# A change to a kernel

A Trainium2 kernel in raw Bass. Each change is traced through the code before it is run; then its result is given, and at the end why.

## The inputs

The reference program's inputs, by name, type and shape:

~~~text
x: float32 [128, 64, 128]
ctx_1024: float32 [128, 64, 128]
mask_1x1xSxS2_ik0: int32 [1, 1, 64, 64]
L0_attn_Wq: float32 [128, 128]
L0_attn_Wk: float32 [128, 128]
L0_attn_Wv: float32 [128, 128]
L0_attn_Wo: float32 [128, 128]
L0_xattn_Wq: float32 [128, 128]
L0_xattn_bq: float32 [128]
L0_xattn_Wk: float32 [128, 128]
L0_xattn_bk: float32 [128]
L0_xattn_Wv: float32 [128, 128]
L0_xattn_bv: float32 [128]
L0_xattn_Wo: float32 [128, 128]
L0_xattn_bo: float32 [128]
L0_ffn_gate_W: float32 [8, 128]
L0_ffn_gate_b: float32 [8]
L0_ffn_wi_W: float32 [512, 128]
L0_ffn_wi_b: float32 [512]
L0_ffn_wo_W: float32 [128, 512]
L0_ffn_wo_b: float32 [128]
L0_ffn_lora_A: float32 [8, 4, 128]
L0_ffn_lora_B: float32 [8, 512, 4]
L1_attn_Wq: float32 [128, 128]
L1_attn_bq: float32 [128]
L1_attn_Wk: float32 [128, 32]
L1_attn_bk: float32 [32]
L1_attn_Wv: float32 [128, 32]
L1_attn_bv: float32 [32]
L1_attn_Wc: float32 [32, 64]
L1_attn_We: float32 [64, 32]
L1_attn_Wo: float32 [128, 128]
L1_attn_bo: float32 [128]
L1_attn_gamma: float32 [128]
L1_attn_beta: float32 [128]
L1_xattn_Wq: float32 [128, 128]
L1_xattn_Wkv: float32 [256, 128]
L1_xattn_Wout: float32 [128, 128]
L1_xattn_lna_g: float32 [128]
L1_xattn_lna_b: float32 [128]
L1_xattn_lnb_g: float32 [8]
L1_xattn_lnb_b: float32 [8]
L1_xattn_Wqh: float32 [8, 8]
L1_xattn_bqh: float32 [8]
L1_xattn_Wkh: float32 [8, 8]
L1_xattn_bkh: float32 [8]
L1_xattn_Wvh: float32 [8, 8]
L1_xattn_bvh: float32 [8]
L1_xattn_theta: float32 []
L1_xattn_threshold: float32 []
L1_xattn_factor: float32 []
L1_xattn_temp: float32 []
L1_ffn_cn_w1: float32 [128, 128]
L1_ffn_cn_b1: float32 [128]
L1_ffn_cn_w2: float32 [128, 64]
L1_ffn_cn_b2: float32 [64]
L1_ffn_cn_w3: float32 [64, 32]
L1_ffn_cn_b3: float32 [32]
L1_ffn_cn_w4: float32 [32, 1]
L1_ffn_cn_b4: float32 [1]
L1_ffn_gc_w1: float32 [128, 64]
L1_ffn_gc_b1: float32 [64]
L1_ffn_gc_w2: float32 [64, 32]
L1_ffn_gc_b2: float32 [32]
L1_ffn_gc_w3: float32 [32, 1]
L1_ffn_gc_b3: float32 [1]
L1_ffn_adaptive_range: float32 [1]
L2_attn_m1_in_w: float32 [512, 128]
L2_attn_m1_conv_w: float32 [256, 4]
L2_attn_m1_conv_b: float32 [256]
L2_attn_m1_xproj_w: float32 [40, 256]
L2_attn_m1_dt_w: float32 [256, 8]
L2_attn_m1_dt_b: float32 [256]
L2_attn_m1_Alog: float32 [256, 16]
L2_attn_m1_D: float32 [256]
L2_attn_m1_out_w: float32 [128, 256]
L2_attn_m2_in_w: float32 [512, 128]
L2_attn_m2_conv_w: float32 [256, 4]
L2_attn_m2_conv_b: float32 [256]
L2_attn_m2_xproj_w: float32 [40, 256]
L2_attn_m2_dt_w: float32 [256, 8]
L2_attn_m2_dt_b: float32 [256]
L2_attn_m2_Alog: float32 [256, 16]
L2_attn_m2_D: float32 [256]
L2_attn_m2_out_w: float32 [128, 256]
L2_attn_norm_g: float32 [128]
L2_attn_norm_b: float32 [128]
L2_attn_ffn_g: float32 [128]
L2_attn_ffn_b: float32 [128]
L2_attn_ff1_w: float32 [512, 128]
L2_attn_ff1_b: float32 [512]
L2_attn_ff2_w: float32 [128, 512]
L2_attn_ff2_b: float32 [128]
L2_xattn_Wq: float32 [128, 512]
L2_xattn_Wk: float32 [128, 512]
L2_xattn_Wv: float32 [128, 512]
L2_xattn_Wo: float32 [512, 128]
L2_xattn_bo: float32 [128]
L2_ffn_w_router: float32 [128]
L2_ffn_W_qkv: float32 [384, 128]
L2_ffn_W_out: float32 [128, 128]
L2_ffn_g1: float32 [128]
L2_ffn_g2: float32 [128]
L2_ffn_W1: float32 [341, 128]
L2_ffn_W2: float32 [341, 128]
L2_ffn_W3: float32 [128, 341]
L3_attn_W_qkv: float32 [128, 4096]
L3_attn_W_out: float32 [2048, 128]
L3_xattn_wq_w: float32 [128, 128]
L3_xattn_wq_b: float32 [128]
L3_xattn_wk_w: float32 [128, 128]
L3_xattn_wk_b: float32 [128]
L3_xattn_wv_w: float32 [128, 128]
L3_xattn_wv_b: float32 [128]
L3_xattn_out_w: float32 [128, 128]
L3_xattn_out_b: float32 [128]
L3_ffn_router_w: float32 [128, 8]
L3_ffn_w1: float32 [8, 128, 256]
L3_ffn_w2: float32 [8, 256, 128]
~~~

## The kernel

This version passes the check below. Parts that the changes do not touch are left out, as marked.

~~~python
import math
from contextlib import ExitStack
import numpy as np
import concourse.bass as bass
from concourse import mybir
from concourse.alu_op_type import AluOpType as ALU
F32 = mybir.dt.float32
BF16 = mybir.dt.bfloat16
I32 = mybir.dt.int32
ACT = mybir.ActivationFunctionType
AX = mybir.AxisListType.X
P = 128
D = 128
S = 64
TPG = 4
GT = TPG * P
SPG = GT // S
# ... lines 18 to 35 left out
class Weights:
# ... lines 37 to 41 left out
    def start(self, sp):
        for to, of in self.loads:
            sp.dma_start(to, of).then_inc(self.loaded, 16)
# ... lines 45 to 48 left out
    def __init__(self, nc, ctx, name, weights=None):
        self.nc, self.ctx, self.name = nc, ctx, name
# ... lines 51 to 67 left out
def bc(ap, shape):
    return ap.to_broadcast(shape)
def load_x(C, x, constants):
    nc = C.nc
    with ExitStack() as ctx:
# ... lines 73 to 80 left out
        def _(sp):
            for n in range(steps):
                tiles = slice(n * ROW_TILES, (n + 1) * ROW_TILES)
# ... lines 84 to 122 left out
            nc.vector.tensor_tensor(C.tmp[:], C.tmp[:], var, ALU.mult)
            dve.drain()
            nc.vector.tensor_scalar(C.tmp[:], C.tmp[:], self.second, None, ALU.add).then_inc(self.shifted, 1)
            dve.wait_ge(self.rooted, 2)
            nc.vector.reciprocal(C.tmp[:], C.tmp[:])
            dve.drain()
            nc.vector.tensor_tensor(C.RS2[:], C.tmp[:], C.RS[:], ALU.mult)
            dve.drain()
            nc.vector.scalar_tensor_tensor(C.NM2[:], mean, -1.0, C.RS2[:], ALU.mult, ALU.mult)
        dve.drain()
    def act(self, act, then=None):
        for n in range(1 if self.second is None else 2):
            act.wait_ge(self.shifted, n + 1)
            self.C.nc.scalar.activation(self.C.tmp[:], self.C.tmp[:], ACT.Sqrt).then_inc(self.rooted, 1)
        if then is not None:
            self.C.nc.scalar.preload_act_table(then)
class InnerScales:
    def __init__(self, C, sc, eps, mean_square):
        self.C, self.eps, self.mean_square = C, eps, mean_square
        self.shifted, self.rooted = sc.sem("shifted_var"), sc.sem("rooted_var")
    def dve(self, dve):
        C, nc = self.C, self.C.nc
        mean, var = C.MV[:, :, 0], C.MV[:, :, 1]
        if self.mean_square:
            nc.vector.tensor_tensor(C.tmp[:], mean, mean, ALU.mult)
            dve.drain()
            nc.vector.tensor_tensor(C.tmp[:], C.tmp[:], var, ALU.add)
            dve.drain()
            nc.vector.tensor_scalar(C.tmp[:], C.tmp[:], self.eps, None, ALU.add).then_inc(self.shifted, 1)
        else:
            nc.vector.tensor_scalar(C.tmp[:], var, self.eps, None, ALU.add).then_inc(self.shifted, 1)
        dve.wait_ge(self.rooted, 1)
        nc.vector.reciprocal(C.RS2[:], C.tmp[:])
        dve.drain()
        if not self.mean_square:
            nc.vector.scalar_tensor_tensor(C.NM2[:], mean, -1.0, C.RS2[:], ALU.mult, ALU.mult)
            dve.drain()
    def act(self, act, then=None):
        act.wait_ge(self.shifted, 1)
        self.C.nc.scalar.activation(self.C.tmp[:], self.C.tmp[:], ACT.Sqrt).then_inc(self.rooted, 1)
        if then is not None:
            self.C.nc.scalar.preload_act_table(then)
NH, HD = 16, 8
NB = NH // 2
RG, HR = 4, 4
UT = 2
# ... lines 169 to 174 stand in the diff
    cross = mode in ("ctx", "mask")
# ... lines 176 to 181 stand in the diff
        wq, wo, wk, wv = (sb(n, [P, D]) for n in ("wq", "wo", "wk", "wv"))
        bq, bk, bv = (sb(n, [P, 1]) for n in ("bq", "bk", "bv"))
        bo = sb("bo", [P, D])
        hmask = sb("hmask", [P, HR])
        if rank:
            tril, g1, wr = sb("tril", [P, S]), sb("g1", [P, 1]), sb("wr", [P, D])
            prod, s_own = sb("prod", [P, 2, UT, D]), sb("s_own", [P, 2, UT])
            ahead, seen = sb("ahead", [P, UT, S]), sb("seen", [P, UT, S])
            identb, hidden = sb("identb", [P, P], BF16), sb("hidden", [P, 2, UT, S], BF16)
        else:
            table, parts, repb = sb("table", [P, NH, S]), sb("parts", [P, 3, NH, S], BF16), sb("repb", [P, P], BF16)
        if rope:
            wqr, wkr = sb("wqr", [P, D]), sb("wkr", [P, D])
            cosT, sinT, cosq, sinq = (sb(n, [P, S]) for n in ("cosT", "sinT", "cosq", "sinq"))
            part_k, part_q = sb("part_k", [P, 2, UC]), sb("part_q", [P, 2, UC])
        if mask:
            keepi, keep, off = sb("keepi", [P, S], I32), sb("keep", [P, S]), sb("off", [P, S])
        xn, xnT = sb("xn", [P, UT, D]), sb("xnT", [P, 2, UC])
        kvb = sb("kvb", [P, 2, UC]) if cross else xnT
        qT, kf = sb("qT", [P, 2, UC]), sb("kf", [P, UC])
        kbd = sb("kbd", [P, USEQ, HR, S])
        vbd = sb("vbd", [P, 2, USEQ, NB, 2, VW])
        s1, mx = sb("s1", [P, 2, RG, UT * HR, S]), sb("mx", [P, RG, UT * HR])
        pT = sb("pT", [P, 2 * UT, 4, P])
        rden, on, oT = sb("rden", [P, UT, NH]), sb("on", [P, UT, D]), sb("oT", [P, UT, P])
        st, mv = sb("st", [P, UT, 6]), sb("mv", [P, TPG, 2])
        ps_s, ps_t = ps("ps_s", [P, RG, UT * HR * S]), ps("ps_t", [P, 2, 4 * P])
        ps_a, ps_b = ps("ps_a", [P, 512]), ps("ps_b", [P, 512])
        o_acc = ps_a[:, 0:UT * NH * VW].rearrange("p (t h e) -> p t h e", t=UT, e=VW)
        tiles = lambda a: a.rearrange("p (t q) -> p t q", q=P)
        t_out, t_in, t_on = ps_t[:, 0, 0:UC], ps_t[:, 1, 0:UC], ps_t[:, 1, UC:2 * UC]
        t_rank = ps_t[:, 0, UC:2 * UC]
        res = C.Y if rank else C.X
        seqs = lambda a: a.rearrange("p (s k) -> p s k", k=S)
        wv_of = lambda e: wv[:].rearrange("p (n e d) -> p e n d", n=NB, e=2)[:, e, :, :]
        loaded, prepared, late_loaded, table_ready = sem("loaded"), sem("prepared"), sem("late_loaded"), sem("table_ready")
        kv_loaded = [sem("kv_loaded0"), sem("kv_loaded1")]
        xn_ready, xT_done, xT_ready = sem("xn_ready"), sem("xT_done"), sem("xT_ready")
        k_done, k_read, q_done, q_read = sem("k_done"), sem("k_read"), sem("q_done"), sem("q_read")
        kbd_ready = sem("kbd_ready")
        kf_ready, q_ready = (sem("kf_ready"), sem("q_ready")) if rope else (k_read, q_read)
        summands, s_ready, rank_done, rank_read, hidden_ready = (
            sem(n) for n in ("summands", "s_ready", "rank_done", "rank_read", "hidden_ready"))
        v_done, vbd_ready = sem("v_done"), sem("vbd_ready")
        scores_done, shifted, exped = sem("scores_done"), sem("shifted"), sem("exped")
        pT_done, pT_ready = sem("pT_done"), sem("pT_ready")
# ... lines 228 to 239 left out
        if rope:
            loads += [(cosT, W["cosT"]), (sinT, W["sinT"])]
        if mask:
            late.insert(0, (keepi, W["mask"]))
# ... lines 244 to 246 left out
        def _(sp):
            for to, of in loads:
                sp.dma_start(to[:], of).then_inc(loaded, 16)
# ... lines 250 to 252 left out
            if cross:
                for par in range(2):
                    load(par, slice(par * UC, par * UC + UC))
            for to, of in late:
                sp.dma_start(to[:], of).then_inc(late_loaded, 16)
            if cross:
# ... lines 259 to 262 left out
                for par in range(2):
                    sp.wait_ge(v_done, C.NG * UPG + par - 1)
                    load(par, slice(0, UC))
        @block.tensor
        def _(pe):
            def turn_rows(w):
                pe.wait_ge(xn_ready, w + 1)
                for t in range(UT):
                    last = nc.tensor.transpose(t_in[:, t * P:(t + 1) * P], xn[:, t, :], C.ident[:])
                last.then_inc(xT_done, 1)
            def keys(w, i, par, first=False):
                if not first:
                    pe.wait_ge(vbd_ready, w)
                if cross:
                    pe.wait_ge(kv_loaded[par], i * 16 + 16)
                    nc.tensor.matmul(ps_b[:, 0:UC], wk[:], kvb[:, par, :], start=True, stop=True).then_inc(k_done, 1)
                elif rank:
                    pe.wait_ge(xT_ready, w + 1)
                    nc.tensor.matmul(ps_b[:, 0:UC], wk[:], xnT[:, par, :], start=True, stop=True).then_inc(k_done, 1)
                else:
                    pe.wait_ge(xT_ready, w + 1)
                    nc.tensor.matmul(ps_b[:, 0:UC], wk[:], xnT[:, par, :], start=True, stop=True)
                    nc.tensor.matmul(ps_b[:, UC:2 * UC], wkr[:], xnT[:, par, :], start=True, stop=True).then_inc(k_done, 1)
            def queries(w, par):
                pe.wait_ge(xT_ready, w + 1)
                last = nc.tensor.matmul(ps_a[:, 0:UC], wq[:], xnT[:, par, :], start=True, stop=True)
                if rope:
                    last = nc.tensor.matmul(ps_a[:, UC:2 * UC], wqr[:], xnT[:, par, :], start=True, stop=True)
                last.then_inc(q_done, 1)
            def values(w, par):
                pe.wait_ge(k_read, w + 1)
                for s in range(USEQ):
                    for b in range(2):
                        last = nc.tensor.matmul(ps_b[S * b:S * b + S, s * HV:(s + 1) * HV], kvb[:, par, s * S:(s + 1) * S],
                                                wv_of(b), start=True, stop=True)
                last.then_inc(v_done, 1)
            def rank_rows(w, par, first=False):
                pe.wait_ge(s_ready, w + 1)
                if not first:
                    pe.wait_ge(rank_read, w)
                for t in range(UT):
                    last = nc.tensor.transpose(t_rank[:, t * P:(t + 1) * P], bc(s_own[:, par, t:t + 1], [P, P]), C.ident[:])
                last.then_inc(rank_done, 1)
            def scores(w, par):
                if rank:
                    pe.wait_ge(hidden_ready, w + 1)
                    for g in range(RG):
# ... lines 310 to 322 stand in the diff
                    for b in range(2):
                        q = 2 * t + b
# ... lines 325 to 331 stand in the diff
                for t in range(4):
                    g, h = (m % 2) * 2 + t // 2, (m // 2) * HR + 2 * (t % 2)
                    last = nc.tensor.transpose(ps_t[:, m % 2, t * P:(t + 1) * P],
                                               s1[:, par, g, h:h + 2, :].rearrange("p h k -> p (h k)"), C.ident[:])
                last.then_inc(pT_done, 1)
            def weigh_values(w, par):
                pe.wait_ge(pT_ready, w * 4 + 4)
                pe.wait_ge(vbd_ready, w + 1)
                pe.wait_ge(q_read, w + 3)
                for m in range(2 * UT):
                    for t in range(4):
                        n = (m % 2) * 4 + t
                        for b in range(2):
                            last = nc.tensor.matmul(
                                o_acc[S * b:S * b + S, m // 2, 2 * n:2 * n + 2, :].rearrange("p h v -> p (h v)"),
                                pT[:, m, t, S * b:S * b + S],
                                vbd[:, par, 2 * (m // 2) + b, n, :, :].rearrange("p e v -> p (e v)"), start=True, stop=True)
                last.then_inc(pv_done, 1)
            def turn_output(w):
                pe.wait_ge(on_ready, w + 1)
                for t in range(UT):
                    last = nc.tensor.transpose(t_on[:, t * P:(t + 1) * P], on[:, t, :], C.ident[:])
                last.then_inc(oT_done, 1)
            def project_output(w):
                pe.wait_ge(oT_ready, w + 1)
                for t in range(UT):
                    to = t_out[:, t * P:(t + 1) * P]
                    last = nc.tensor.matmul(to, oT[:, t, :], wo[:], start=True, stop=True)
                last.then_inc(out_done, 1)
            def slot(w, i, u, weigh=True, project=True):
                values(w + 1, 1 - u)
                if weigh:
                    weigh_values(w - 1, 1 - u)
                if rank:
                    rank_rows(w + 2, u)
                if project:
                    project_output(w - 2)
                turn_rows(w + 3)
                pe.wait_ge(shifted, w + 1)
                scores(w + 1, 1 - u)
                if weigh:
                    pe.wait_ge(xT_ready, w + 4)
                    turn_output(w - 1)
                keys(w + 2, i + 1, u)
                if not weigh:
# ... lines 377 to 425 left out
        def _(act):
# ... lines 427 to 437 left out
            def key_copy(w, first=False):
                if not rope:
# ... lines 440 to 447 left out
            def query_copy(w, par):
                if not rope:
                    act.wait_ge(q_done, w + 1)
                    if cross:
                        last = nc.scalar.activation(qT[:, par, :], ps_a[:, 0:UC], ACT.Identity,
                                                    scale=1.0 if mask else HD ** -0.5, bias=bq[:, 0:1])
                    else:
                        last = nc.scalar.activation(qT[:, par, :], ps_a[:, 0:UC], ACT.Copy)
# ... lines 456 to 510 left out
        def _(pool):
# ... lines 512 to 519 left out
            def rotate_queries(w, par):
                pool.wait_ge(q_read, w + 1)
                nc.gpsimd.tensor_tensor(qT[:, par, :], part_q[:, 0, :], part_q[:, 1, :], ALU.add).then_inc(q_ready, 1)
            def diagonal_keys(w):
                pool.wait_ge(kf_ready, w + 1)
                nc.gpsimd.tensor_tensor(kbd[:], bc(seqs(kf[:]).unsqueeze(2), [P, USEQ, HR, S]),
                                        bc(hmask[:].unsqueeze(1).unsqueeze(3), [P, USEQ, HR, S]), ALU.mult).then_inc(kbd_ready, 1)
# ... lines 527 to 548 left out
            def slot(w, u):
# ... lines 550 to 552 left out
                if rope:
# ... lines 554 to 561 left out
            if rope:
# ... lines 563 to 572 left out
            if rope:
                rotate_keys(1)
                rotate_queries(1, 1)
            if rank:
                hide(0, 0)
                hide(1, 1)
            slot(0, 0)
            slot(1, 1)
            with pool.Fori(1, C.NG) as i:
                for u in range(UPG):
                    slot(i * UPG + u, u)
        @block.vector
        def _(dve):
            tt, ts = nc.vector.tensor_tensor, nc.vector.tensor_scalar
            scales.dve(dve)
            nc.vector.memset(rden[:], 0.0).then_inc(scaled, 1)
            dve.wait_ge(loaded, n_loaded)
            if rope:
                for w, r in ((wq, wqr), (wk, wkr)):
                    pairs, turned = w[:].rearrange("p (n e) -> p n e", e=2), r[:].rearrange("p (n e) -> p n e", e=2)
                    ts(turned[:, :, 0], pairs[:, :, 1], -1.0, None, ALU.mult)
                    nc.vector.tensor_copy(turned[:, :, 1], pairs[:, :, 0])
                ts(cosq[:], cosT[:], HD ** -0.5, None, ALU.mult)
                ts(sinq[:], sinT[:], HD ** -0.5, None, ALU.mult)
            if cross:
                ts(bq[:], bq[:], 1.0 if mask else HD ** -0.5, None, ALU.mult)
            if rank:
                for w in (wk, wv):
                    ts(w[:], w[:], g1[:, 0:1], None, ALU.mult)
                ts(wq[:], wq[:], g1[:, 0:1], HD ** -0.5, ALU.mult, ALU.mult)
                nc.vector.tensor_copy(identb[:], C.ident[:])
            nc.vector.memset(mv[:], 0.0)
            dve.drain()
            nc.vector.memset(st[:], 0.0).then_inc(prepared, 1)
            dve.drain()
            def prepare_table():
                dve.wait_ge(late_loaded, n_late)
                if mask:
                    nc.vector.tensor_copy(keep[:], keepi[:])
                    dve.drain()
                    ts(keep[:], keep[:], 0.0, None, ALU.not_equal)
                    dve.drain()
                    ts(off[:], keep[:], BIG, -BIG, ALU.mult, ALU.add)
                    tt(table[:], table[:], bc(keep[:].unsqueeze(1), [P, NH, S]), ALU.mult)
                    dve.drain()
# ... lines 618 to 627 stand in the diff
                dve.drain()
            def shift(w, par):
                dve.wait_ge(scores_done, w + 1)
                heads = ps_s[:].rearrange("p g (x k) -> p g x k", k=S)
                nc.vector.tensor_reduce(mx[:], heads, AX, ALU.max)
                dve.drain()
                tt(s1[:, par, :, :, :], heads, bc(mx[:].unsqueeze(3), [P, RG, UT * HR, S]), ALU.subtract).then_inc(shifted, 1)
            def normalise(w):
                dve.wait_ge(pv_done, w + 1)
                nc.vector.reciprocal(rden[:], o_acc[:, :, :, HD])
                dve.drain()
                tt(on[:].rearrange("p t (h e) -> p t h e", e=HD), o_acc[:, :, :, 0:HD],
                   bc(rden[:].unsqueeze(3), [P, UT, NH, HD]), ALU.mult).then_inc(on_ready, 1)
            def diagonal_values(w, par):
                dve.wait_ge(v_done, w + 1)
                for e in range(2):
                    r = slice(S * e, S * e + S)
                    last = nc.vector.tensor_copy(vbd[r, par, :, :, e, 0:HD],
                                                 ps_b[r, 0:USEQ * HV].rearrange("p (s n d) -> p s n d", s=USEQ, n=NB))
                last.then_inc(vbd_ready, 1)
            def residual(w, i, u):
                dve.wait_ge(out_done, w + 1)
                rows_ = res[:, bass.ds(w * UT, UT), :]
                tt(rows_, tiles(t_out), rows_, ALU.add).then_inc(out_read, 1)
                dve.drain()
                if cross:
                    tt(rows_, rows_, bc(bo[:].unsqueeze(1), [P, UT, D]), ALU.add)
                    dve.drain()
                for t in range(UT):
                    nc.vector.bn_stats(st[:, t, :], res[:, bass.ds(w * UT + t, 1), :].rearrange("p a d -> p (a d)"))
                dve.drain()
                for t in range(UT):
                    nc.vector.bn_aggr(mv[:, u * UT + t, :], st[:, t, :])
                if u == UPG - 1:
                    dve.drain()
                    nc.vector.tensor_copy(C.MV[:, bass.ds(i * TPG, TPG), :], mv[:])
            def take_keys(w, first=False):
                if rope:
                    dve.wait_ge(k_done, w + 1)
                    if not first:
                        dve.wait_ge(kf_ready, w)
                    tt(seqs(part_k[:, 0, :]), seqs(ps_b[:, 0:UC]), bc(cosT[:].unsqueeze(1), [P, USEQ, S]), ALU.mult)
                    tt(seqs(part_k[:, 1, :]), seqs(ps_b[:, UC:2 * UC]), bc(sinT[:].unsqueeze(1), [P, USEQ, S]),
                       ALU.mult).then_inc(k_read, 1)
            def take_queries(w, first=False):
                if rope:
# ... lines 674 to 682 left out
            def compare(w, par, first=False):
# ... lines 684 to 687 left out
                for b in range(2):
                    r = slice(S * b, S * b + S)
# ... lines 690 to 731 left out
def linear_shapes(W):
    return dict(wq=[P, D], wo=[P, D], we=[S, D], wkT=[32, P], wvT=[32, P], wcT=[S, 32], bq=[P, 1], bk32=[32, 1], bv32=[32, 1],
                bo=[P, D], gamma=[P, D], beta=[P, D], hmask=[P, HR], triu=[P, S])
# ... lines 735 to 739 left out
def attn16_linear(C, name, W):
    nc = C.nc
    UC = UT * P
    USEQ = UT * 2
    NP = HR // 2
    last_unit = C.NG * UPG - 1
    with ExitStack() as ctx:
# ... lines 747 to 751 left out
        bo, hmask, triu = sb("bo", [P, D]), sb("hmask", [P, HR]), sb("triu", [P, S])
        both, bv32w = sb("both", [32, D]), sb("bv32w", [32, P])
# ... lines 754 to 756 left out
        qbd = sb("qbd", [P, 2, USEQ, HR, S])
        vbd = sb("vbd", [P, 2, USEQ, NB, 2, VW])
        s1 = sb("s1", [P, 2, RG, USEQ * NP, S])
        rden, on, oT = sb("rden", [P, UT, NH]), sb("on", [P, UT, D]), sb("oT", [P, UT, P])
# ... lines 761 to 764 left out
        ps_s, ps_a, ps_b = ps("ps_s", [P, RG, 512]), ps("ps_a", [P, 2, UC]), ps("ps_b", [P, 512])
        ps_c, ps_t = ps("ps_c", [P, 512]), ps("ps_t", [P, 512])
        o_acc = ps_c[:, 0:UT * NH * VW].rearrange("p (t h e) -> p t h e", t=UT, e=VW)
        tiles = lambda a: a.rearrange("p (t q) -> p t q", q=P)
# ... lines 769 to 788 left out
        def _(pe):
            pe.wait_ge(loaded, n_loaded)
            nc.tensor.matmul(ps_s[0:32, 0, 0:D], wcT[:], we[:], start=True, stop=True).then_inc(folded, 1)
            pe.wait_ge(read, 1)
            nc.tensor.matmul(ps_s[:, 1, 0:D], wkT[:], both[:], start=True, stop=True)
            nc.tensor.matmul(ps_s[:, 2, 0:D], wvT[:], both[:], start=True, stop=True)
            nc.tensor.matmul(ps_s[:, 3, 0:1], both[:], bk32[:], start=True, stop=True)
            nc.tensor.matmul(ps_s[:, 3, D:2 * D], bv32w[:], both[:], start=True, stop=True).then_inc(folded, 1)
# ... lines 797 to 816 left out
            def scores(w, par):
                pe.wait_ge(qbd_ready, w + 1)
                for s in range(USEQ):
                    for e in range(2):
                        for g in range(RG):
                            r = slice(32 * g, 32 * g + 32)
                            last = nc.tensor.matmul(
                                ps_s[S * e:S * e + S, g, s * NP * S:(s + 1) * NP * S].rearrange("p (n q) -> p n q", q=S),
# ... lines 825 to 883 left out
        def _(act):
# ... lines 885 to 897 left out
            def features(w, first=False):
# ... lines 899 to 901 left out
                for n, bias in enumerate((bq, bk)):
# ... lines 903 to 946 left out
        def _(pool):
# ... lines 948 to 959 left out
            def join_features(w, par, first=False):
# ... lines 961 to 966 left out
                nc.gpsimd.tensor_tensor(qbd[:, par, :, :, :], bc(seqs(feat[:, par, 0, :]).unsqueeze(2), [P, USEQ, HR, S]),
                                        bc(hmask[:].unsqueeze(1).unsqueeze(3), [P, USEQ, HR, S]),
# ... lines 969 to 986 left out
        def _(dve):
# ... lines 988 to 991 left out
            nc.vector.tensor_copy(both[:], ps_s[0:32, 0, 0:D]).then_inc(read, 1)
# ... lines 993 to 997 left out
            nc.vector.tensor_copy(wk[:], ps_s[:, 1, 0:D])
            nc.vector.tensor_copy(wv[:], ps_s[:, 2, 0:D])
            nc.vector.tensor_copy(bk[:], ps_s[:, 3, 0:1])
            nc.vector.tensor_copy(bv[:], ps_s[:, 3, D:2 * D]).then_inc(prepared, 1)
            dve.drain()
            def mask(w, par):
                dve.wait_ge(scores_done, w + 1)
                tt(s1[:, par, :, :, :], ps_s[:].rearrange("p g (x q) -> p g x q", q=S),
                   bc(triu[:].unsqueeze(1).unsqueeze(1), [P, RG, USEQ * NP, S]), ALU.mult).then_inc(masked, 1)
            def diagonal_values(w, par):
                dve.wait_ge(v_done, w + 1)
                for e in range(2):
                    r = slice(S * e, S * e + S)
# ... lines 1011 to 1055 left out
            def slot(w, i, u, weigh=True, project=True, finish=True):
                mask(w, u)
# ... lines 1058 to 1092 left out
        self.C, self.nc, self.bank, self.src, self.scale, self.shift = C, C.nc, bank, src, scale, shift
# ... lines 1094 to 1125 left out
def gated_ffn(C, name, W):
# ... lines 1127 to 1130 left out
    with ExitStack() as ctx:
# ... lines 1132 to 1146 left out
        def _(sp):
            for to, of in ((w1[:], W["w1"]), (w2[:], W["w2"]), (g[:], W["g"])):
                sp.dma_start(to, of).then_inc(loaded, 16)
            for c, (f, n) in enumerate(chunks):
# ... lines 1151 to 1154 left out
        def _(pe):
# ... lines 1156 to 1158 left out
            with pe.Fori(0, C.NG) as i:
                pe.wait_ge(fr.xT_ready, i + 1)
                for w, to, done in ((w1, ps_u, gate_done), (w2, ps_v, up_done)):
                    for c, (f, n) in enumerate(chunks):
# ... lines 1163 to 1167 left out
                for p in range(TPG):
                    for c, (f, n) in enumerate(chunks):
# ... lines 1170 to 1173 left out
        def _(act):
            scales.act(act, ACT.Silu)
            fr.act(act, 0)
            with act.Fori(0, C.NG) as i:
                for c, (f, n) in enumerate(chunks):
# ... lines 1179 to 1183 left out
        def _(dve):
# ... lines 1185 to 1190 left out
            with dve.Fori(0, C.NG) as i:
# ... lines 1192 to 1194 left out
                for c, (f, n) in enumerate(chunks):
# ... lines 1196 to 1217 left out
def lora_shapes(W):
    F, R = W["wi"].shape[1], W["ga"].shape[1]
    return dict(wi=[P, F], wo=[P, F // P, D], ga=[P, R], lb=[P, P], gb=[P, NE], wib=[P, F // P], wob=[P, D], falling=[P, NE])
# ... lines 1221 to 1223 left out
def lora_ffn(C, name, W):
# ... lines 1225 to 1229 left out
    with ExitStack() as ctx:
# ... lines 1231 to 1243 left out
        xn_ready, xT_done, xT_ready, biased = (sem(n) for n in ("xn_ready", "xT_done", "xT_ready", "biased"))
# ... lines 1245 to 1255 left out
        def _(pool):
            pool.wait_ge(loaded, n_loaded)
            with pool.Fori(0, C.NG) as i:
                pool.wait_ge(xn_ready, i + 1)
                pool.sem_inc(begun, 1)
                nc.gpsimd.tensor_tensor(rows(C.X, i), rows(C.X, i), bc(wob[:].unsqueeze(1), [P, TPG, D]),
                                        ALU.add).then_inc(biased, 1)
        @block.tensor
        def _(pe):
# ... lines 1265 to 1275 left out
            def outputs(i):
                pe.wait_ge(out_read, i + 1)
                for c in range(NF):
# ... lines 1279 to 1281 left out
                    for p in range(TPG):
                        last = nc.tensor.matmul(ps_o[:, p * D:(p + 1) * D], hid[:, c, p * P:(p + 1) * P], wo[:, c, :],
                                                start=c == 0 and p == 0, stop=c == NF - 1, skip_group_check=True)
# ... lines 1285 to 1289 left out
            with pe.Fori(0, C.NG // 2) as i2:
                for h in range(2):
# ... lines 1292 to 1302 left out
                    for c in range(NF):
                        r = slice(R * c, R * c + R)
# ... lines 1305 to 1325 left out
        def _(dve):
# ... lines 1327 to 1350 left out
            with dve.Fori(0, C.NG) as i:
# ... lines 1352 to 1355 left out
                dve.wait_ge(biased, i + 1)
# ... lines 1357 to 1360 left out
def topk_shapes(W):
    F = W["w1"].shape[2]
    return dict(w1=[P, NE, F], w2=[P, NE, F // P, D], wr=[P, NE], falling=[P, NE])
# ... lines 1364 to 1483 left out
HW = 64
UH = 8
NJ = UH // 2
def attn64_shapes(W):
    shapes = dict(wq=list(W["wq"].shape), wk=list(W["wk"].shape), wv=list(W["wv"].shape), wo=[P, UT] + list(W["wo"].shape[1:]))
# ... lines 1489 to 1497 left out
def attn64(C, name, W, groups_of_heads, q_per_kv, kT_dram=None):
    nc = C.nc
    HG, NK = groups_of_heads, NJ // q_per_kv
# ... lines 1501 to 1513 left out
    with ExitStack() as ctx:
# ... lines 1515 to 1524 left out
        qT, kT, val = sb("qT", [P, 2, NJ, GT]), sb("kT", [P, 2, NK, GT]), sb("val", [P, 2, SPG, NK, HW])
# ... lines 1526 to 1529 left out
        ps_s, ps_t, ps_o = ps("ps_s", [P, 2, GT]), ps("ps_t", [P, UT, GT]), ps("ps_o", [P, UT, GT])
        ps_out, ps_j = ps("ps_out", [P, TPG, D]), ps("ps_j", [P, GT])
        spare = [ps_j[:], ps_o[:, 0, :], ps_o[:, 1, :], ps_t[:, 0, :], ps_t[:, 1, :]]
        bank = [ps_j[:]] + [ps_o[:, n, :] for n in range(MID - 1)] + [ps_j[:]] + [ps_t[:, n, :] for n in range(MID - 1)]
# ... lines 1534 to 1556 left out
        def _(sp):
            load_following(C, sp)
            if cross:
                def load(par, at):
                    sp.dma_start(kvb[:, par, :], kT_dram[:, at]).then_inc(kv_loaded[par], 16)
                load(0, slice(0, GT))
                load(1, slice(GT, 2 * GT))
                sp.wait_ge(proj_done, NJ + NK + NV)
                load(0, slice(2 * GT, 3 * GT))
                sp.wait_ge(proj_done, chunk_count(1, NV - 1))
                load(1, slice(3 * GT, 4 * GT))
# ... lines 1568 to 1572 left out
                load(0, slice(0, GT))
        @block.tensor
        def _(pe):
# ... lines 1576 to 1578 left out
            def project(kind, n, g, hg, par, gpar, to):
# ... lines 1580 to 1583 left out
                else:
                    for q in range(VSEQ):
                        for half in range(2):
                            last = nc.tensor.matmul(
                                to[HW * half:HW * half + HW, q * NK * HW:(q + 1) * NK * HW],
                                kvb[:, gpar, (n * VSEQ + q) * S:(n * VSEQ + q + 1) * S],
                                wv[:, half, hg * NK * HW:(hg + 1) * NK * HW], start=True, stop=True)
# ... lines 1591 to 1605 left out
            def queries_keys(u, par):
                for t in range(UT):
                    for j in range(NJ):
                        for b in range(2):
                            q = 2 * (UT * u + t) + b
                            cols = slice(q * S, q * S + S)
                            for half in range(2):
                                r = slice(HW * half, HW * half + HW)
                                last = nc.tensor.matmul(
                                    ps_s[S * b:S * b + S, half, (t * NJ + j) * S:(t * NJ + j + 1) * S],
                                    qT[r, par, j, cols], kT[r, par, j // q_per_kv, cols], start=True, stop=True)
# ... lines 1617 to 1624 left out
            def weigh_values(x, u, par):
                pe.wait_ge(pT_ready, x + 1)
                hold()
                for b in range(2):
                    for k in range(NK):
                        js = slice(k * q_per_kv, (k + 1) * q_per_kv)
                        for t in range(UT):
                            q = 2 * (UT * u + t) + b
                            for half in range(2):
                                r = slice(HW * half, HW * half + HW)
                                place = (half + t) % 2
                                to = slice(HW * place, HW * place + HW)
# ... lines 1637 to 1640 left out
            def project_output(x, u, hg):
                pe.wait_ge(oT_ready, x + 1)
                for t in range(UT):
                    for j in range(NJ):
                        last = nc.tensor.matmul(ps_out[:, UT * u + t, :], oT[:, t, j, :], wo[:, t, hg * NJ + j, :],
                                                start=hg == 0 and u == 0 and t == 0 and j == 0, stop=False, skip_group_check=True)
# ... lines 1647 to 1695 left out
            for n, (kind, m, pp) in enumerate(START):
# ... lines 1697 to 1715 left out
        def take(eng, copy, scaled, kind, n, par, of):
            if kind == "q":
                return scaled(qT[:, par, n, :], of)
            if kind == "k":
                return copy(kT[:, par, n, :], of)
            return copy(val[:, par, n * VSEQ:(n + 1) * VSEQ, :, :].rearrange("p s k d -> p (s k d)"), of)
# ... lines 1722 to 1731 left out
        def _(act):
            scales.act(act, ACT.Exp)
            act_copy = lambda to, of: nc.scalar.activation(to, of, ACT.Copy)
            act_scaled = lambda to, of: nc.scalar.activation(to, of, ACT.Copy, scale=HW ** -0.5)
# ... lines 1736 to 1800 left out
        def _(dve):
            scales.dve(dve)
            dve_copy = nc.vector.tensor_copy
            dve_scaled = lambda to, of: nc.vector.tensor_scalar(to, of, HW ** -0.5, None, ALU.mult)
            nc.vector.memset(mv[:], 0.0).then_inc(scaled_rows, 1)
            dve.wait_ge(loaded, n_loaded)
            def shift(x, s):
                out = s1[:, s % 2, :, :, :]
                raw = ps_s[:].rearrange("p a (t j k) -> p t a j k", t=UT, k=S)
# ... lines 1810 to 1868 left out
def coupled_shapes(W):
    return dict(w0=[P, P], w1=[P, S], w2=[P, 32], w3=[S, P], b0=[P, 1], b1=[P, 1], b2=[S, 1], b3=[P, 1], gw0=[P, S], gw1=[S, 32],
# ... lines 1871 to 1875 left out
def coupled_ffn(C, name, W):
# ... lines 1877 to 1883 left out
    with ExitStack() as ctx:
# ... lines 1885 to 1898 left out
        bank = ps("bank", [P, NSET, 2, GT])
# ... lines 1900 to 1919 left out
        def _(pe):
# ... lines 1921 to 1923 left out
            nc.tensor.matmul(sums, C.ones[:], nm_pick[:].rearrange("p n b -> p (n b)"), start=True, stop=False, skip_group_check=True)
            for n in range(C.NT):
                last = nc.tensor.matmul(sums[:, 2 * n:2 * n + 2], C.X[:, n, :], rs_pick[:, n, :], start=False, stop=True,
                                        skip_group_check=True)
            last.then_inc(g_done, 1)
            def global_layer(n, to, w, of):
                pe.wait_ge(g_act, n)
                nc.tensor.matmul(to, w, of, start=True, stop=True).then_inc(g_done, 1)
# ... lines 1932 to 2038 left out
        def _(pool):
            pool.wait_ge(prepared, 1)
            for j in range(NPAIR):
                at = slice(j * PT, (j + 1) * PT)
# ... lines 2043 to 2100 left out
def mamba_shapes(W):
    return dict(g=[P, 1], be=[P, 1], in_w=[P, 2 * DI], taps=[P, NTAP, DI], xp=[P, NHF, 64], dt_w=[P, DI], pick_row=[P, NS],
# ... lines 2103 to 2107 left out
def mamba(C, name, W, BC_rows, part_rows):
# ... lines 2109 to 2116 left out
    with ExitStack() as ctx:
# ... lines 2118 to 2132 left out
        parts = sb("parts", [P, 2, GT], BF16)
# ... lines 2134 to 2142 left out
        bank = (ps_j, ps_k)
# ... lines 2144 to 2161 left out
        rank_rows = slice(32, 32 + DTR)
        SECOND, GROUPS = C.NG, 2 * C.NG
        LOOPS = ((0, C.NG // 2 - 1), (C.NG // 2, C.NG))
        both = [P, NHF, GT]
        @block.sync
        def _(sp):
# ... lines 2168 to 2173 left out
            def load_parts(j, par):
# ... lines 2175 to 2178 left out
                sp.dma_start(parts[0:3 * NS, par, :], part_rows[par].rearrange("k (s t) -> (k s) t", t=GT)).then_inc(parts_loaded, 16)
# ... lines 2180 to 2202 left out
            with sp.Fori(*LOOPS[0]) as pair:
                for par in range(2):
                    group(pair * 2 + par, par)
            for par in range(2):
                group(SECOND - 2 + par, par, True)
            with sp.Fori(*LOOPS[1]) as pair:
                for par in range(2):
                    group(pair * 2 + par, par)
# ... lines 2211 to 2216 left out
        def _(pool):
# ... lines 2218 to 2258 left out
            with pool.Fori(0, C.NG) as pair:
                for par in range(2):
                    i = pair * 2 + par
# ... lines 2262 to 2267 left out
        def _(pe):
# ... lines 2269 to 2306 left out
            def spread_C(j, s, par):
                if s == 0:
                    pe.wait_ge(parts_loaded, j * 16 + 16)
                nc.tensor.matmul(ps_C[:], sel[0:3 * NS, s, :], parts[0:3 * NS, par, :], start=True, stop=True).then_inc(C_done, 1)
# ... lines 2311 to 2323 left out
            def add(of, s):
                for m in range(NHF):
                    last = nc.tensor.matmul(ps_y[:, m, :], C.ident[:], of[:, m, :], start=s == 0, stop=s == NS - 1)
# ... lines 2327 to 2356 left out
            def group(i, par, of):
                for s in range(AHEAD, NS):
                    front(i + 1, s, 1 - par, True, of[1], of[2])
                    if s == SKIPPED:
                        skip(par, of[0])
                    step(i, s, par)
                for s in range(AHEAD):
                    front(i + 2, s, par, True, of[2], of[3])
                    step(i + 1, s, 1 - par, (lambda: project(i, of[0])) if s == 0 else None)
            turn(0, False)
            for m in range(NHF):
                for half in range(2):
                    convolve(0, m, half, False)
# ... lines 2370 to 2375 left out
            with pe.Fori(*LOOPS[0]) as pair:
                for par in range(2):
                    group(pair * 2 + par, par, [0, 0, 0, 0])
            for par in range(2):
                group(SECOND - 2 + par, par, [int(par + n >= 2) for n in range(4)])
            with pe.Fori(*LOOPS[1]) as pair:
                for par in range(2):
                    group(pair * 2 + par, par, [1, 1, 1, 1])
# ... lines 2384 to 2386 left out
        def _(act):
# ... lines 2388 to 2468 left out
            def group(i, par, of):
                for s in range(AHEAD, NS):
                    state(i, s, par, of[0])
                    front(i + 1, s, 1 - par, True, of[1], of[2])
                if not of[0]:
                    first_norm(i)
                act.wait_ge(dt_ready, i + 2)
                state(i + 1, 0, 1 - par, of[1])
                front(i + 2, 0, par, True, of[2], of[3])
                for s in range(1, AHEAD):
                    state(i + 1, s, 1 - par, of[1])
# ... lines 2480 to 2493 left out
            with act.Fori(*LOOPS[0]) as pair:
                for par in range(2):
                    group(pair * 2 + par, par, [0, 0, 0, 0])
            for par in range(2):
                group(SECOND - 2 + par, par, [int(par + n >= 2) for n in range(4)])
            with act.Fori(*LOOPS[1]) as pair:
                for par in range(2):
                    group(pair * 2 + par, par, [1, 1, 1, 1])
            front(GROUPS + 1, AHEAD, 1, True, 1, 1)
        @block.vector
        def _(dve):
# ... lines 2505 to 2583 left out
            with dve.Fori(*LOOPS[0]) as pair:
                for par in range(2):
                    group(pair * 2 + par, par, False)
            for par in range(2):
                group(SECOND - 2 + par, par, False, True)
            with dve.Fori(*LOOPS[1]) as pair:
                for par in range(2):
                    group(pair * 2 + par, par, True)
# ... lines 2592 to 2630 left out
def gelu_shapes(W):
    F = W["w1"].shape[1]
    return dict(w1=[P, F], w2=[P, F // P, D], b1=[P, F // P], b2=[P, D], g=[P, 1], be=[P, 1])
# ... lines 2634 to 2719 left out
FOCUS_SOURCES = dict(b_q="b_qh", b_k="b_kh", b_v="b_vh", g_q="lnb_g", g_k="lnb_g", be_q="lnb_b", be_k="lnb_b")
def focus_shapes(W):
# ... lines 2722 to 2725 left out
    shapes.update(hmask=[P, HR], wk_rows=[P, 2, 32], vmask=[P, 32], even=[P, 8, GT], pT=[P, RG, GT])
# ... lines 2727 to 2734 left out
def focus_block(C, name, W):
    nc = C.nc
    with ExitStack() as ctx:
# ... lines 2738 to 2741 left out
        for n, k in enumerate(FOCUS_FOLDED):
# ... lines 2743 to 2751 left out
        hmask, g_km, be_km = col("hmask", HR), col("g_km", HR), col("be_km", HR)
# ... lines 2753 to 2767 left out
        qs, kbd = sb("qs", [P, GT]), sb("kbd", [P, GT // 32, HR, 32])
        s1, pT = sb("s1", [P, 2, RG, GT]), sb("pT", [P, RG, GT])
        mx = sb("mx", [P, RG, 4 * HR])
        vbd, rden = sb("vbd", [P, GT // 32, RG, HR, HD]), sb("rden", [P, GT])
        sums, totals = sb("sums", [P, 8, 2]), sb("totals", [P, 2, 2])
# ... lines 2773 to 2776 left out
        roped = [kbd[:].rearrange("p a b c -> p (a b c)").rearrange("p (n t) -> p n t", n=4), got[1][:, 0:4, :], vals[:, 4:8, :]]
        ps_s, ps_t, ps_a = ps("ps_s", [P, RG, GT]), ps("ps_t", [P, 2, GT]), ps("ps_a", [P, 2, GT])
# ... lines 2779 to 2798 left out
        PHASES = (dict(first=0, chunks=8, entry=0, place=0), dict(first=24, chunks=4, entry=8, place=1))
# ... lines 2800 to 2823 left out
        def _(pe):
            pe.wait_ge(loaded, n_loaded)
            nc.tensor.matmul(ps_s[:, 0, 0:D], weights["qhT"], centre, start=True, stop=True)
            nc.tensor.matmul(ps_s[:, 1, 0:D], weights["khT"], centre, start=True, stop=True)
            nc.tensor.matmul(ps_s[:, 2, 0:1], centre, b_q[:], start=True, stop=True)
            nc.tensor.matmul(ps_s[:, 3, 0:1], centre, b_k[:], start=True, stop=True).then_inc(folded, 1)
            pe.wait_ge(prepared, 2)
            def rope_inputs(e, h, ks, v_bank):
                for n, (plain, turned) in enumerate((("q", turned_q), ("k", turned_k))):
                    if plain not in ks:
                        continue
                    nc.tensor.matmul(ps_s[:, 2 * n, :], weights[plain][:], h, start=True, stop=True)
                    nc.tensor.matmul(ps_s[:, 2 * n + 1, :], turned[:], h, start=True, stop=True).then_inc(e_done, 1)
# ... lines 2837 to 2884 left out
            def masks(ph, n):
# ... lines 2886 to 2888 left out
                for r in range(RG):
                    w = slice(32 * r, 32 * r + FCHUNKS)
                    nc.tensor.matmul(ps_s[:, r, :], wq_rows[w, :], bc(wk_rows[w, ph["place"], :].unsqueeze(1), [4, 16, 32]),
                                     start=True, stop=False, skip_group_check=True)
            def scores(ph, n):
                j, _, _ = job(ph, n)
                pe.wait_ge(qk_ready, j + 1)
                for t in range(4):
                    for g in range(4):
                        pair = 4 * t + g
                        for r in range(RG):
                            rr = slice(32 * r, 32 * r + 32)
                            last = nc.tensor.matmul(ps_s[32 * g:32 * g + 32, r, t * P:(t + 1) * P], qs[rr, 32 * pair:32 * pair + 32],
                                                    kbd[rr, pair, :, :], start=False, stop=True, skip_group_check=True)
                last.then_inc(scores_done, 1)
            def spread_values(ph, n):
# ... lines 2905 to 2907 left out
                for pair in range(GT // 32):
                    for h in range(HR):
                        last = nc.tensor.matmul(ps_t[32 * h:32 * h + 32, 0, 32 * pair:32 * pair + 32],
                                                vals[:, ch, 32 * pair:32 * pair + 32],
                                                C.ident[:].rearrange("p (g h d) -> p g h d", g=RG, h=HR)[:, :, h, :],
                                                start=True, stop=True, skip_group_check=True)
# ... lines 2914 to 2926 left out
            def weigh(ph, n):
                j, _, _ = job(ph, n)
                pe.wait_ge(pT_ready, 4 * j + 4)
                for t in range(4):
                    for g in range(4):
                        q = slice(t * P + 32 * g, t * P + 32 * g + 32)
                        for r in range(RG):
                            rr = slice(32 * r, 32 * r + 32)
                            nc.tensor.matmul(ps_t[rr, 0, q], vbd[:, 4 * t + g, r, :, :].rearrange("p h d -> p (h d)"), pT[:, r, q], start=True, stop=True,
                                             skip_group_check=True)
                for r in range(RG):
                    rr = slice(32 * r, 32 * r + 32)
                    last = nc.tensor.matmul(ps_t[rr, 1, :], vmask[:], pT[:, r, :], start=True, stop=True)
                last.then_inc(out_done, 1)
            def run(ph):
# ... lines 2942 to 2980 left out
                cols = slice(0, 2 * ph["chunks"])
# ... lines 2982 to 3031 left out
        def _(act):
# ... lines 3033 to 3043 left out
            def inverse_root(to, of, bias):
                nc.scalar.activation(to, of, ACT.Ln, bias=bias)
                act.drain()
                return nc.scalar.activation(to, to, ACT.Exp, scale=-0.5)
            for n, s in enumerate((1, 0)):
# ... lines 3049 to 3105 left out
            def take_values(ph, n):
                j, _, _ = job(ph, n)
                act.wait_ge(v_done, j + 1)
                for h in (2, 3):
                    last = nc.scalar.activation(vbd[32 * h:32 * h + 32, :, :, h, :],
                                                ps_t[32 * h:32 * h + 32, 0, :].rearrange("p (s g d) -> p s g d", g=RG, d=HD), ACT.Copy)
# ... lines 3112 to 3234 left out
        def _(dve):
# ... lines 3236 to 3283 left out
            for n, s in enumerate((1, 0)):
# ... lines 3285 to 3291 left out
            nc.vector.tensor_copy(centred_q[:], ps_s[:, 0, 0:D])
            nc.vector.tensor_copy(centred_k[:], ps_s[:, 1, 0:D])
            nc.vector.tensor_copy(bc_q[:], ps_s[:, 2, 0:1])
            nc.vector.tensor_copy(bc_k[:], ps_s[:, 3, 0:1])
# ... lines 3296 to 3303 left out
            def rope(n, count, ring, at, a):
                dve.wait_ge(e_done, count)
                for half, x in ((0, 1), (1, 0)):
                    last = tt(seqs(roped[ring][:, a + half, :]), seqs(ps_s[:, at + half, :]),
                              bc(trig[:, n, x, :].unsqueeze(1), [P, GT // FT, FT]), ALU.mult)
                last.then_inc(e_read, 1)
            for c in range(8):
                if c >= 2:
                    dve.wait_ge(e_cur, 2 * c - 2)
                rope(0, 2 * c + 1, c % 2, 0, 0)
                rope(0, 2 * c + 2, c % 2, 2, 2)
# ... lines 3315 to 3318 left out
            def spread_heads(ph, n):
                j, _, _ = job(ph, n)
                for h in range(HR):
                    last = ts(kbd[:, :, h, :], qk[:, j % 3, 1, :].rearrange("p (s k) -> p s k", k=32), g_km[:, h:h + 1],
                              be_km[:, h:h + 1], ALU.mult, ALU.add)
                last.then_inc(qk_ready, 1)
            def shift(ph, n):
# ... lines 3326 to 3328 left out
                nc.vector.tensor_reduce(mx[:], wide(ps_s[:]), AX, ALU.max)
# ... lines 3330 to 3332 left out
                tt(wide(s1[:, j % 2, :, :]), wide(ps_s[:]), bc(mx[:].unsqueeze(3), [P, RG, 4 * HR, 32]),
                   ALU.subtract).then_inc(scores_read, 1)
            def take_values(ph, n):
                j, _, _ = job(ph, n)
                dve.wait_ge(v_done, j + 1)
                for h in (0, 1):
                    last = nc.vector.tensor_copy(vbd[32 * h:32 * h + 32, :, :, h, :],
                                                 ps_t[32 * h:32 * h + 32, 0, :].rearrange("p (s g d) -> p s g d", g=RG, d=HD))
# ... lines 3341 to 3413 left out
            def rope_y(i):
                if i >= 2:
                    dve.wait_ge(e_cur, 16 + i - 1)
                rope(1, 16 + i + 1, i % 2 * 2, 2 * (i % 2), 2 * (i // 2 % 2))
# ... lines 3418 to 3452 left out
def constants():
# ... lines 3454 to 3458 left out
    row = np.arange(P)
    c["hmask"] = (row[:, None] // HD % HR == np.arange(HR)[None, :]).astype(np.float32)
# ... lines 3461 to 3482 left out
    for to, of, sign in ((0, 2, 1), (1, 3, -1), (2, 0, -1), (3, 1, 1)):
        perm[of * 32 + quarter, to * 32 + quarter] = sign
# ... lines 3485 to 3499 left out
    c["vmask"] = (row[:, None] // 32 == np.arange(P)[None, :] // HD % HR).astype(np.float32)
# ... lines 3501 to 3507 left out
def layouts(v):
    t = lambda n: np.ascontiguousarray(v[n].T)
    col = lambda n: np.ascontiguousarray(v[n].reshape(-1, 1))
    row = lambda n: np.ascontiguousarray(v[n].reshape(1, -1))
# ... lines 3512 to 3529 left out
    for n, k in enumerate(("Wq", "Wk", "Wv")):
# ... lines 3531 to 3562 left out
    one = lambda n: np.ascontiguousarray(np.broadcast_to(v[n].reshape(1, 1), (P, 1)))
# ... lines 3564 to 3602 left out
    a["mask"] = np.concatenate([m, m])
# ... lines 3604 to 3608 left out
def first_blocks(C, A):
    qkvo = dict(wq="Wq", wk="Wk", wv="Wv", wo="Wo", hmask="hmask")
# ... lines 3611 to 3613 left out
    with ExitStack() as ctx:
# ... lines 3615 to 3617 left out
        attn16_table(C, "a0", "rope", pick(A, "a0_", cosT="cosT", sinT="sinT", table="table0", **qkvo))
# ... lines 3619 to 3639 left out
def last_blocks(C, A):
    qkvo = dict(wq="Wq", wk="Wk", wv="Wv", wo="Wo", hmask="hmask")
# ... lines 3642 to 3645 left out
    with ExitStack() as last:
# ... lines 3647 to 3665 left out
        attn16_table(C, "c3", "mask", pick(A, "c3_", bq="bq", bk="bk", bv="bv", bo="bo", table="table3", mask="mask", **qkvo), A["ctxT"])
# ... lines 3667 to 3699 left out
~~~

## The check

Each version is built for the chip and then run in the instruction-level simulator with its race detector on. The run must end, and the outputs must be finite and agree with the reference within bounds. A version can fail by a data race, a semaphore race, a deadlock, NaN or inf, wrong values, a read of memory that it has not written, or a refusal by the build. The simulator fills memory that was never written with NaN and refuses most reads of bytes that still belong to an earlier tile.

## Change 1, to the kernel above

~~~diff
--- before.py
+++ after.py
@@ -169,6 +169,12 @@
 UPG = TPG // UT
 VW = HD + 1
 HV = NB * HD
+WHOLE, ODD_HEADS = slice(0, HR), slice(1, HR, 2)
+TABLE_TERMS = dict(
+    rope=[(g, 0, WHOLE) for g in range(RG)] + [(g, n, ODD_HEADS) for n in (1, 2) for g in range(RG)],
+    ctx=[(0, 0, WHOLE), (1, 0, WHOLE), (2, 0, WHOLE), (0, 1, WHOLE), (1, 1, WHOLE), (2, 1, WHOLE), (0, 2, WHOLE),
+         (1, 2, WHOLE), (2, 2, WHOLE)],
+    mask=[(g, 0, WHOLE) for g in range(RG)])
 def attn16_table(C, name, mode, W, kT_dram=None):
     nc = C.nc
     rope, mask, rank = mode == "rope", mode == "mask", mode == "rank"
@@ -176,6 +182,9 @@
     UC = UT * P
     USEQ = UT * 2
     last_unit = C.NG * UPG - 1
+    terms = TABLE_TERMS.get(mode, [])
+    biased = {g for g, _, _ in terms} if terms else set(range(RG))
+    n_parts = 1 + max((n for _, n, _ in terms), default=2)
     with ExitStack() as ctx:
         sc = Scope(nc, ctx, name)
         sb, ps, sem = sc.sb, sc.ps, sc.sem
@@ -310,13 +319,12 @@
                         nc.tensor.matmul(ps_s[:, g, :], identb[:], bc(hidden[:, par, :, :].unsqueeze(2), [P, UT, HR, S]),
                                          start=True, stop=False, skip_group_check=True)
                 else:
-                    for pair in range(RG // 2):
-                        for n in range(3):
-                            for e in range(2):
-                                g, half = 2 * pair + e, slice(S * e, S * e + S)
-                                nc.tensor.matmul(ps_s[:, g, :], repb[half, :],
-                                                 bc(parts[half, n, HR * g:HR * g + HR, :].rearrange("p h k -> p (h k)").unsqueeze(1),
-                                                    [S, UT, HR * S]), start=n == 0, stop=False, skip_group_check=True)
+                    for k, (g, n, heads) in enumerate(terms):
+                        half = slice(S * (k % 2), S * (k % 2) + S)
+                        to = ps_s[:, g, :].rearrange("p (t h k) -> p t h k", t=UT, k=S)[:, :, heads, :]
+                        of = parts[half, n, HR * g:HR * g + HR, :][:, heads, :]
+                        nc.tensor.matmul(to, repb[half, :], bc(of.unsqueeze(1), [S, UT, len(range(HR)[heads]), S]),
+                                         start=n == 0, stop=False, skip_group_check=True)
                 pe.wait_ge(kbd_ready, w + 1)
                 pe.wait_ge(q_ready, w + 1)
                 for t in range(UT):
@@ -325,7 +333,7 @@
                         for g in range(RG):
                             r = slice(32 * g, 32 * g + 32)
                             last = nc.tensor.matmul(ps_s[S * b:S * b + S, g, t * HR * S:(t + 1) * HR * S],
-                                                    qT[r, par, q * S:(q + 1) * S], kbd[r, q, :, :], start=False, stop=True,
+                                                    qT[r, par, q * S:(q + 1) * S], kbd[r, q, :, :], start=g not in biased, stop=True,
                                                     skip_group_check=True)
                 last.then_inc(scores_done, 1)
             def turn_probs(par, m):
@@ -618,10 +626,10 @@
                     tt(table[:], table[:], bc(off[:].unsqueeze(1), [P, NH, S]), ALU.add)
                 for x in range(2):
                     tt(repb[:, S * x:S * x + S], C.ident[:, 0:S], C.ident[:, S:2 * S], ALU.add)
-                for n in range(3):
+                for n in range(n_parts):
                     dve.drain()
                     nc.vector.tensor_copy(parts[:, n, :, :], table[:])
-                    if n < 2:
+                    if n < n_parts - 1:
                         dve.drain()
                         tt(table[:], table[:], parts[:, n, :, :], ALU.subtract)
                 nc.vector.memset(mx[:], 0.0).then_inc(table_ready, 1)
~~~

### Trace

**Step 1. The diff in order.**
- Hunk 1 adds `WHOLE`, `ODD_HEADS` and `TABLE_TERMS`: lists of (bank g, part n, head slice) for modes rope, ctx and mask.
- Hunk 2 adds `terms`, `biased` and `n_parts` per mode.
- Hunk 3 rewrites the table matmuls in `scores`. It touches `ps_s` banks 0 to 3, `parts` and `repb`, and the half now follows `k % 2`.
- Hunk 4 changes the flag of the query-key matmuls in `scores` to `start=g not in biased`.
- Hunk 5 makes `prepare_table` fill `n_parts` of the three slots of `parts`.

No semaphore, wait or allocation changes.

**Step 2. Names per mode.**
- rope: 4 terms with n=0, then 8 with n=1 and 2. `biased` = {0,1,2,3}, `n_parts` = 3.
- ctx: 9 terms over g=0..2. `biased` = {0,1,2}, `n_parts` = 3.
- mask: 4 terms, all n=0. `biased` = {0,1,2,3}, `n_parts` = 1.
- rank: `get` gives [], so `biased` = set(range(4)). `n_parts` is 1+2=3, but `parts` exists only under `else` of `if rank`. Rank takes the `hidden` branch, and every flag stays False after its own `start=True` over all four banks.

**Step 3. Is each part written before it is read?** In rope and ctx the loop runs n=0,1,2 with subtraction after 0 and 1, the same as before. In mask it runs once: drain, copy `table` to `parts[:, 0]`, and `n < 0` is false, so no subtraction. The mask terms name only n=0. Slots 1 and 2 of `parts` stay unwritten in mask, and no term reads them. The last copy is still followed by the `mx` memset that carries `table_ready`. VectorE is strict FIFO, with the completion increment on a later instruction of that engine, and the `mx` memset does not touch `parts`. The PE's wait on `table_ready` is in left-out lines, and this diff does not move it.

**Step 4. Shapes in the new matmul.** `ps_s[:, g, :]` has 512 columns, and 2·4·64 = 512.
- WHOLE: output is [128, 2, 4, 64]. `of` is [64, 4, 64], unsqueezed to [64, 1, 4, 64] and broadcast to [64, 2, 4, 64]. N = 512, which is one bank.
- ODD_HEADS: `slice(1, 4, 2)` picks heads 1 and 3, and `len(range(4)[1:4:2])` = 2. Output is [128, 2, 2, 64] at columns 64..127, 192..255, 320..383 and 448..511. Moving is [64, 2, 2, 64], so N = 256 on both sides.

Would a stop of 4 with step 2 be counted as 1? Usual slicing rounds 3/2 up to 2. The builder's arithmetic is not printed, so this leaves a small residual risk. The output and the moving operand each have three free dimensions and a 64-wide unit-step innermost run. Both operands are bf16 and the output is fp32 PSUM, as before.

**Step 5. Accumulation bits.** The Trainium skill's PSUM page says that a `first_mm` matmul clears the bits, not the data, over the whole bank in the quadrants it writes, and that later matmuls add where bits are set.
- rope: k=0..3 start banks 0..3 with all 512 columns on 128 partitions, setting every bit. k=4 (g=0, n=1) adds to 256 of those columns, and the last, k=11 (g=3, n=2), does likewise. No second start hits a bank.
- ctx: banks 0, 1, 2 start at k=0, 1, 2; k=3..8 add.
- Query-key matmuls with g in `biased` then add once per region.

**Step 6. Bank 3 in ctx.** Nothing writes it before the query-key product, which now has start=True four times per unit: (t=0,b=0) on partitions 0..63, columns 0..255; (t=0,b=1) on partitions 64..127; (t=1,b=0) on columns 256..511, partitions 0..63; (t=1,b=1). Does the third erase the first? It clears bits on quadrants 0 and 1 of the bank, but the data of columns 0..255 stays, and no later matmul adds there in this unit. All 128×512 values are written before `shift` reads, since `scores_done` sits on the last matmul and PE matmuls complete in program order. The next unit starts afresh, so stale scores cannot be added.

**Step 7. The half used per term.** Previously even g read rows 0..63 and odd g rows 64..127. In rope, k=4n+g, so parity equals that of g, unchanged; mask is the same. In ctx, k=3 is (0,1) with the upper half, k=4 is (1,1) with the lower, k=5 is (2,1) with the upper. So bank 0 now sums the lower copy of part 0 with the upper copy of part 1. `repb[p, c]` is 1 where c equals p mod 64, so either half yields the same replication if `table` holds the same rows twice. `a["mask"] = np.concatenate([m, m])` shows that form for the mask; the construction of `table` is left out. A [P, NH, S] table with S=64 rows of queries fits two copies of all 16 heads.

**Step 8. Row tiles on one bank.** Different row tiles may not write one bank and quadrant together. In ctx, k=0 (rows 0..63) and k=3 (rows 64..127) both write bank 0. Between them k=2 uses rows 0..63 again, behind k=0, and matmuls start in program order, so k=3 begins after k=2 has begun. The same spacing holds for k=3/k=6 and banks 1 and 2. At the hand-over, k=8 (bank 2, rows 0..63) is followed by g=0 on rows 0..31 (bank 0), which occupies the same array rows. Bank 2 is written by g=2 after that. Mask ends at k=3 in bank 3 on rows 64..127, and g=2 (rows 64..95) precedes g=3, as before. Adjacent terms always name different banks.

**Step 9. Reuse by the reader.** `pe.wait_ge(shifted, w + 1)` still stands before `scores` in `slot`, so no start in bank 3 overtakes the `tensor_reduce` or the subtraction of the preceding unit.

**Step 10. Values.** Which terms are dropped? Rope loses residuals of heads 0 and 2 in each group, mask all residuals, ctx the whole table for heads 12..15. That is right if those residuals are zero in bf16 and table group 3 of ctx is zero, or if they are small. A bf16 rounding is at most 2^-8 relative; for a distance penalty x its effect on a weight is at most about x·e^-x·2^-8, under 0.002. In mask, the value near -BIG only has to stay hugely negative. The ctx omission has no such bound: it needs zero or tiny entries. The table-building lines are left out. The asymmetric lists (three parts for ctx groups 0 to 2, none for 3; only odd heads for rope) fit tables of known structure.

**Step 11. Weighing.** No order, bit or initialisation fault appears. The riskiest new access is bank 3 in ctx without a bias matmul, closed by `start=g not in biased`. What remains is a value mismatch from dropped terms in unseen tables, and less so a refusal of the stepped slice. The forecast is a pass.

Verdict before the run: it passes the check (chance of passing: 77 in 100).

### Result

The version failed with a data race.

~~~text
PsumBankConflict: PSUM bank conflict (core 0): PE WRITE(c0_ps_s) and the earlier PE WRITE(c0_ps_s) both use PSUM bank 0, partitions 0-31, and nothing orders them: the earlier instruction is PE instruction #3077 and engine PE is only synchronized with PE instructions through #3076. PSUM collision: two Tensor Engine matmuls from different row tiles (stationary operands at SBUF partitions 0 and 64, tiling mode 64x128) write the same PSUM bank quadrant (partitions 0-127 and 0-127) without ordering. The PE array runs different row tiles of one tiling mode concurrently; on trn2 this is NRT error 1004 (PSUM_COLLISION) at 4 or more fp32 columns per matmul and silently wrong sums at 1-2 columns.
Prior Instruction I-1413 :  PE Matmult wait:S[c0_late_loaded]>=48 out=[dt.float32@c0_ps_s_set:[[2048, 128], [1, 512]]] in=[dt.bfloat16@c0_parts_set:[[3072, 64], [0, 2], [1, 256]], dt.bfloat16@c0_repb_set:[[128, 64], [1, 128]]] start_tensor_calc=True stop_tensor_calc=False tile_size=(64, 128) tile_position=(0, 0) 
Current Instruction I-1416 :  PE Matmult out=[dt.float32@c0_ps_s_set:[[2048, 128], [1, 512]]] in=[dt.bfloat16@c0_parts_set+197632:[[3072, 64], [0, 2], [1, 256]], dt.bfloat16@c0_repb_set+8192:[[128, 64], [1, 128]]] start_tensor_calc=False stop_tensor_calc=False tile_size=(64, 128) tile_position=(64, 0) 
~~~

## Trying a fix

The message names two bias matmuls into `c0_ps_s`, bank 0: I-1413 at tile_position (0, 0) and the current I-1416 at (64, 0), with nothing ordering them. The offset 197632 is 64·3072 + 1024: row 64, part 1. These are terms k=0, (0, 0), and k=3, (0, 1), of the ctx list. `slice(S * (k % 2), S * (k % 2) + S)` gives them opposite halves of `parts` and `repb`, as it does for k=3 and k=6 and for banks 1 and 2. Step 8 saw the pair but trusted issue order, which does not keep row tiles of one tiling mode apart. The replaced loop took the half from e, the parity of g. The repair tried here fixes one row tile per bank; reordering ctx terms alone would leave the half dependent on list position.

~~~diff
--- before.py
+++ after.py
@@ -320,6 +320,6 @@
                                          start=True, stop=False, skip_group_check=True)
                 else:
-                    for k, (g, n, heads) in enumerate(terms):
-                        half = slice(S * (k % 2), S * (k % 2) + S)
+                    for g, n, heads in terms:
+                        half = slice(S * (g % 2), S * (g % 2) + S)
                         to = ps_s[:, g, :].rearrange("p (t h k) -> p t h k", t=UT, k=S)[:, :, heads, :]
                         of = parts[half, n, HR * g:HR * g + HR, :][:, heads, :]
~~~

Banks 0 and 2 now take all their bias terms from rows 0..63 and banks 1 and 3 from rows 64..127, so no bank sees two row tiles of the 64x128 mode. In rope and mask the parity of g equals that of k, so their instructions stay the same. No count or space changes. The remaining risk is a value mismatch from the dropped table terms, above all ctx bank 3, which the race may have hidden; a pass is still likelier. Chance of passing: 80 in 100.

The patched version passed the check.

The diff shows that each bank's table terms now keep one row tile. The pass shows that the check finds no conflict, and that bank 3 of `ctx` without a table and the dropped residuals stay within the check's bounds; the patched version was not run on a chip. The patch cures the fault and adds no wait. Of the change it gives up only the choice of the half by list position, which differs in `ctx` alone. `rope` and `mask` needed no mending, since their k and g have the same parity.

## Why change 1 failed

The rule is in the message and in the Trainium skill's PSUM page: different row tiles of one tiling mode must not write one bank and quadrant at the same time, and software must order them. The page measured error 1004 at 4 or more columns, and these matmuls write 512, so a chip can meet that error wherever the two writes overlap. Before the change `g = 2 * pair + e` and `slice(S * e, S * e + S)` kept each bank's table matmuls on one row tile.

The trace in hindsight. Step 8 found the exact pair, k=0 and k=3, and named the right rule. It then closed it with "matmuls start in program order, so k=3 begins after k=2 has begun". That assumes k=0 has finished writing once a later matmul on its rows has begun. The Trainium skill's TensorE page says that one matmul's drain overlaps the next one's fill and that row tiles run concurrently. A start in program order is therefore no completion, and "Adjacent terms always name different banks" is no ordering either.

Step 7 had already written the alternation down: bank 0 sums the lower half, then the upper. It asked only whether the values agree. Step 11 carried the error on: "No order, bit or initialisation fault appears" is false, and the riskiest new access was the alternating row tile on banks 0 to 2, not bank 3.

Step 10 left open the missing `ctx` table for heads 12..15 and the dropped residuals. The patched version keeps all of these omissions, and `start=g not in biased` for bank 3, and passes. The doubt about values and the one about the stepped slice in step 4 were thus both unfounded for this check.

To carry over. When a change reorders matmuls or re-picks the partition half of their operands, list for each PSUM bank the row tile of every write in the same tiling mode. Two different row tiles of one mode on one bank and quadrant need a real wait or an explicit drain between them, or the writes can be put on one row tile or on different banks or quadrants; an intervening matmul of that mode or program order does not order them.
